# A change to a kernel

A Trainium2 kernel in raw Bass. Each change is traced through the code before it is run; then its result is given, and at the end why.

## The inputs

From the reference program:

~~~python
kernel_name = 'mk_recurrent_d1_jaxref_r8_2f67fb'
~~~

The reference program's inputs, by name, type and shape:

~~~text
L0_attn_x: float32 [4, 512, 128]
L0_attn_W_dkv: float32 [128, 32]
L0_attn_W_uk: float32 [32, 512]
L0_attn_W_uv: float32 [32, 512]
L0_attn_W_dq: float32 [128, 64]
L0_attn_W_uq: float32 [64, 512]
L0_attn_W_qr: float32 [64, 256]
L0_attn_W_kr: float32 [128, 32]
L0_attn_W_out: float32 [512, 128]
L0_attn_idx_wq: float32 [128, 256]
L0_attn_idx_wk: float32 [128, 64]
L0_attn_idx_w: float32 [4]
L0_attn_raw_delta: float32 [16]
L0_ffn_wqkv: float32 [2, 128, 1536]
L0_ffn_q_scale: float32 [2, 64]
L0_ffn_k_scale: float32 [2, 64]
L0_ffn_wo: float32 [2, 512, 128]
L0_ffn_ln_g: float32 [2, 128]
L0_ffn_ln_b: float32 [2, 128]
L0_ffn_w1: float32 [2, 128, 682]
L0_ffn_b1: float32 [2, 682]
L0_ffn_w2: float32 [2, 341, 128]
L0_ffn_b2: float32 [2, 128]
~~~

## The kernel

This version passes the check below. Parts that the changes do not touch are left out, as marked.

~~~python
from contextlib import ExitStack
import numpy as np
import concourse.bass as bass
from concourse import mybir
B, L, D = 4, 512, 128
P = 128
TILES = L // P
WIN = 64
NW_T = P // WIN
CKV, CQ, ROPE, HALF = 32, 64, 32, 16
HEADS, DH = 8, 64
IDX_HEADS = 4
TOPK = 96
FAR = TOPK - WIN
LAYERS = 2
INNER = HEADS * DH
HID = 341
HCH = [(0, 128), (128, 128), (256, HID - 256)]
PAIRS = HEADS // 2
SLOTS = 2 * WIN
# ... lines 21 to 24 left out
class Columns:
    def __init__(self):
        self.at, self.n = {}, 0
    def add(self, name, width):
        self.at[name] = (self.n, self.n + width)
        self.n += width
def layout():
# ... lines 32 to 41 left out
    for name, width in (("sel", 2 * P), ("mask_a", 3 * P)):
        r.add(name, width)
# ... lines 44 to 50 stand in the diff
        w.add(name, width)
    s = Columns()
    for name, width in (("uqT", HEADS * CQ), ("ukT", HEADS * CKV), ("uvT", HEADS * CKV), ("out", HEADS * D)):
        s.add(name, width)
    return c, r, w, s
def constants():
    c, r, _, _ = layout()
    a, rot = np.zeros((P, c.n), np.float32), np.zeros((P, r.n), np.float32)
    def put(name, v):
        to, at = (a, c.at) if name in c.at else (rot, r.at)
# ... lines 61 to 68 stand in the diff
    half = np.arange(0, DH, 2, dtype=np.float32)
    inv = (1.0 / np.float32(10000.0) ** (half / np.float32(DH))).astype(np.float32)
    fr = (t[:, None] * inv[None, :]).astype(np.float32).astype(np.float64)
    fr = np.concatenate([fr, fr], 1)
    base = (half.astype(np.float64) + 0.4 * DH) / (1.4 * DH)
# ... lines 74 to 82 stand in the diff
    sgn = np.where(p % ROPE < HALF, -1.0, 1.0)
    th = theta[p % HALF]
    col = np.arange(P)
# ... lines 86 to 101 left out
    row = np.arange(P) // HEADS
# ... lines 103 to 119 left out
        self.full, self.jobs, self.read = full, {}, None
    def start(self, pe, b, job, read, count):
        assert (b, job) not in self.jobs, (b, job)
        self.jobs[b, job] = len(self.jobs) + 1
        if self.read:
            pe.wait_ge(*self.read)
        self.read = read(b, count)
    def more(self, b, job):
        self.jobs[b, job] = len(self.jobs) + 1
    def nth(self, b, job):
        return self.jobs[b, job]
class Signal:
    def __init__(self, sem, a_pass):
        self.sem, self.a_pass = sem, a_pass
    def __call__(self, b, count):
        return self.sem, b * self.a_pass + count
class Signals:
    def __init__(self, make):
        def sem(name, a_pass):
            return Signal(make(name), a_pass)
# ... lines 140 to 151 left out
        self.hT_hi_ready = sem("hT_hi_ready", 4)
        self.sq_ready = sem("sq_ready", 16)
# ... lines 154 to 162 stand in the diff
        self.prob_ready = sem("prob_ready", 8)
        self.recip_ready = sem("recip_ready", 8)
# ... lines 165 to 168 left out
        self.sqh_ready = sem("sqh_ready", 2)
# ... lines 170 to 229 left out
def spin(nc, k, bank, count):
    for _ in range(count):
        nc.tensor.matmul(bank, k.spin_w, k.spin_x, start=True, stop=True)
def project(nc, b, k, scope):
    F, BF, U32 = mybir.dt.float32, mybir.dt.bfloat16, mybir.dt.uint32
    ALU, ACT, AX = mybir.AluOpType, mybir.ActivationFunctionType, mybir.AxisListType
    a, C, W = k.sems, k.C, k.W
    def sb(name, shape, dt=F):
        return k.sb(f"{name}_{b}", shape, dt, scope)
# ... lines 239 to 241 left out
    relu = sb("relu", [P, 2, 2, far_at[TILES]])
    qiT, kiT = sb("qiT", [P, 2, L]), sb("kiT", [P, L])
# ... lines 244 to 253 stand in the diff
    nmax = sb("nmax", [P, TILES, HEADS])
    rsum, rrec = sb("rsum", [P, TILES, HEADS]), sb("rrec", [P, TILES, HEADS])
    pT, oT = sb("pT", [P, 2, HEADS, P]), sb("oT", [P, PAIRS, L])
# ... lines 257 to 259 left out
    lnr, hn, rn, gl, hid = spare[:, 0, :], spare[:, 1, :], spare[:, 2, :], spare[:, 3:5, :], spare[:, 5:8, :]
    rX, rY, rZ, rW, rU = k.rX, k.rY, k.rZ, k.rW, k.rU
    def pair(n):
        return (k.X, rX) if n % 2 == 0 else (k.Y, rY)
    def half(par):
        return slice(DH * par, DH * par + DH)
# ... lines 266 to 282 stand in the diff
            mm = nc.tensor.matmul
            rZ.start(pe, b, "xnT", a.xnT_ready, 1)
# ... lines 285 to 291 stand in the diff
                for c in range(2):
                    last = mm(k.X[:, c, :], W("idxq", c * P, P), k.xnT[:, WIN:], start=True, stop=True)
                last.then_inc(rX.full, 1)
            def index_keys():
                pe.wait_ge(*a.xnT_ready(b, 1))
                rY.start(pe, b, "ki", a.ki_ready, 1)
                mm(k.Y[:, 0, :], W("idxk2"), k.xnT[:, WIN:], start=True, stop=True).then_inc(rY.full, 1)
            def index_scores(i, hp):
# ... lines 300 to 302 left out
                reg, r = pair(hp)
# ... lines 304 to 318 left out
            def latent_windows():
                pe.wait_ge(*a.xnT_ready(b, 1))
                rW.start(pe, b, "ckvs", a.ckvs_ready, 1)
                for i in range(TILES):
                    for w, weight in ((0, "dkv4"), (1, "dkv4"), (1, "kr4")):
                        at, to = i * P + WIN * w, 96 * i + 32 * w + (32 if weight == "kr4" else 0)
                        last = mm(k.Wb[:, to:to + 32], k.xnT[:, at:at + P], W(weight, 0, 32), start=True, stop=True)
                last.then_inc(rW.full, 1)
            def shifted(count):
# ... lines 328 to 356 stand in the diff
                if i == 0:
# ... lines 358 to 380 stand in the diff
                pe.wait_ge(*a.prob_normed(b, TILES * l + i + 1))
                for h in range(HEADS):
                    last = nc.tensor.transpose(k.Z[:, h // 4, (h % 4) * P:(h % 4 + 1) * P], S[:, i, h, :], C("ident"))
                last.then_inc(rZ.full, 1)
# ... lines 385 to 403 left out
                    last = mm(k.Ub[:, tile(i)], W("wo", (l * PAIRS + c) * D, D), oT[:, c, tile(i)],
                              start=(c == 0), stop=(c == PAIRS - 1))
                last.then_inc(rU.full, 1)
            def centre(l):
                rX.start(pe, b, f"centred{l}", a.hn_ready, l + 1)
                shifted(2 * l + 2)
                mm(k.X[:, 0, :], C("centre"), hT[:, WIN:], start=True, stop=True).then_inc(rX.full, 1)
# ... lines 411 to 417 stand in the diff
                r.start(pe, b, f"up{l}.{j}", a.hid_ready, 3 * l + j + 1)
                if j == 0:
# ... lines 420 to 423 left out
                mm(reg[0:n, 1, :], W("w1", l * 2 * HID + off, n), hn, start=True, stop=True).then_inc(r.full, 1)
            def down(l):
                rU.start(pe, b, f"down{l}", a.x2_ready, l + 1)
                for j, (off, n) in enumerate(HCH):
# ... lines 428 to 460 stand in the diff
            weigh_values(0, 1)
            prob_T(0, 2)
# ... lines 463 to 476 left out
            down(0)
# ... lines 478 to 519 stand in the diff
            project_heads(1, 1)
# ... lines 521 to 527 left out
        def _(sp):
            for l in range(LAYERS):
                for i in range(TILES):
                    sp.wait_ge(*a.v_ready(b, TILES * l + i + 1))
                    sp.dma_start(v[half(1), 0, i, :], v[half(0), 1, i, :]).then_inc(a.v_shifted.sem, 16)
                    if i + 1 < TILES:
                        sp.dma_start(v[half(0), 0, i + 1, :], v[half(1), 1, i, :]).then_inc(a.v_shifted.sem, 16)
# ... lines 535 to 538 left out
            sp.wait_ge(*a.far_idx_stored(b, 16 * GR))
# ... lines 540 to 546 stand in the diff
                if i >= 2:
                    pool.wait_ge(*a.far_idx_kept(b, i - 1))
                heads = relu[:, :, :, at].rearrange("p a b n -> p (a b) n")
                nc.gpsimd.tensor_tensor(heads, heads, W("idxw").unsqueeze(2).broadcast_to([P, IDX_HEADS, n]),
                                        ALU.mult).then_inc(a.pool_sum.sem, 1)
                pool.wait_ge(*a.pool_sum(b, 3 * (i - 1) + 1))
                nc.gpsimd.tensor_tensor(relu[:, 0, :, at], relu[:, 0, :, at], relu[:, 1, :, at], ALU.add).then_inc(a.pool_sum.sem, 1)
                pool.wait_ge(*a.pool_sum(b, 3 * (i - 1) + 2))
                c0 = n - P
                nc.gpsimd.tensor_tensor(score[:, i % 2, 0:n], relu[:, 0, 0, at], relu[:, 0, 1, at], ALU.add).then_inc(a.pool_sum.sem, 1)
                pool.wait_ge(*a.pool_sum(b, 3 * (i - 1) + 3))
                nc.gpsimd.tensor_tensor(score[:, i % 2, c0:n], score[:, i % 2, c0:n], C("far_mask"), ALU.add).then_inc(a.score_ready.sem, 1)
            def keep_x():
                nc.gpsimd.tensor_copy(k.x_in[:, :, :], k.x_next[:, :, :]).then_inc(a.x_kept.sem, 1)
            def rope_products():
# ... lines 562 to 575 stand in the diff
                                        rrec[:, i, :].unsqueeze(2).broadcast_to([P, HEADS, SLOTS]),
                                        ALU.mult).then_inc(a.prob_normed.sem, 1)
            add_parts(0, 0)
# ... lines 579 to 604 stand in the diff
            sum_heads(3)
# ... lines 606 to 608 left out
        def _(act):
            op = nc.scalar.activation
            act.wait_ge(rZ.full, rZ.nth(b, "xnT"))
            op(k.xnT[:, WIN:], k.Z[:, 0, :], ACT.Copy).then_inc(a.xnT_ready.sem, 1)
# ... lines 613 to 618 left out
            def relus(i, hp):
                reg, r = pair(hp)
                act.wait_ge(r.full, r.nth(b, f"idx{i}.{hp}"))
                op(relu[:, hp, :, far_at[i]:far_at[i + 1]], reg[:, :, 0:far_width(i)], ACT.Relu).then_inc(a.relu_ready.sem, 1)
            def shift_input():
                act.wait_ge(*a.xnT_ready(b, 1))
                op(hT[64:128, WIN:], k.xnT[64:128, WIN - 1:WIN - 1 + L], ACT.Copy).then_inc(a.hT_hi_ready.sem, 1)
            def shift_x1(l):
                act.wait_ge(*a.x1_ready(b, l + 1))
                op(hT[64:128, WIN:], x1[64:128, 0:L], ACT.Copy).then_inc(a.hT_hi_ready.sem, 1)
# ... lines 629 to 648 stand in the diff
                for h in range(HEADS):
                    last = op(S[:, i, h, :], reg[:, h // 4, (h % 4) * P:(h % 4 + 1) * P], ACT.Exp,
# ... lines 651 to 683 left out
            def rope_magnitude():
                act.wait_ge(rZ.full, rZ.nth(b, "kr"))
                op(k.soft_kr[:, :, :], k.Z, ACT.Abs).then_inc(a.kr_abs.sem, 1)
            def rope_exponential():
                act.wait_ge(*a.kr_abs(b, 1))
                op(k.soft_kr[:, :, :], k.soft_kr[:, :, :], ACT.Exp, scale=-1.0).then_inc(a.kr_exp.sem, 1)
            def rope_logarithm():
                act.wait_ge(*a.kr_exp(b, 1))
# ... lines 692 to 698 stand in the diff
            def inverse_std(l):
                act.wait_ge(*a.lnh_ready(b, l + 1))
                op(rn, lnr, ACT.Exp, scale=-0.5).then_inc(a.rstdh_ready.sem, 1)
            def gelu(l, j):
                off, n = HCH[j]
                reg, r = pair(j)
# ... lines 705 to 707 left out
                op(gl[0:n, j % 2, :], reg[0:n, 0, :], ACT.Gelu, bias=W("b1g", 3 * l + j, 1, rows=n)).then_inc(a.gelu_ready.sem, 1)
# ... lines 709 to 723 stand in the diff
            copy_v(0, 2)
# ... lines 725 to 744 left out
            rope_exponential()
# ... lines 746 to 762 stand in the diff
            relus(2, 0)
# ... lines 764 to 784 left out
        def _(dve):
            ve = nc.vector
            step = k.steps
            def link(ins):
                step[0] += 1
                ins.then_inc(a.dve_step, 1)
                dve.wait_ge(a.dve_step, step[0])
            link(ve.memset(x1[:, 0:1], 0.0))
            link(ve.memset(x2[:, 0:1], 0.0))
            def sum_heads(i):
                n, at = far_width(i), slice(far_at[i], far_at[i + 1])
                out = score[:, i % 2, 0:n]
                dve.wait_ge(*a.relu_ready(b, 2 * i + 2))
                link(ve.tensor_scalar(out, relu[:, 0, 0, at], W("idxw", 0, 1), None, ALU.mult))
                for h in range(1, IDX_HEADS):
                    link(ve.scalar_tensor_tensor(out, relu[:, h // 2, h % 2, at], W("idxw", h, 1), out, ALU.mult, ALU.add))
                link(ve.tensor_tensor(out, out, C("far_mask")[:, P - n:], ALU.add))
            def next_best(i, q):
                n, e = far_width(i), slice(8 * q, 8 * q + 8)
                out = score[:, i % 2, 0:n]
                if i and q == 0:
                    dve.wait_ge(*a.score_ready(b, i))
                link(ve.max(best[:, e], out))
                link(ve.max_index(idx_u[:, e], best[:, e], out))
                if q < FAR // 8 - 1:
                    link(ve.match_replace(out, best[:, e], out, -3.0e38))
            def keep_indices(i):
                link(ve.tensor_copy(idx_f[:, :], idx_u[:, :]))
                if i == 0:
                    link(ve.tensor_tensor(idx_f[:, :], idx_f[:, :], C("keep0"), ALU.mult))
                    link(ve.tensor_tensor(idx_f[:, :], idx_f[:, :], C("fill0"), ALU.add))
                link(ve.transpose(idx_t[:, :], idx_f[:, :]))
                ins = ve.tensor_copy(k.idx_h[:, i, :], idx_t[:, :])
                if i < TILES - 1:
                    ins.then_inc(a.far_idx_kept.sem, 1)
                    dve.wait_ge(*a.far_idx_kept(b, i + 1))
                else:
                    ins.then_inc(a.far_idx_ready.sem, 1)
            def shift_input():
                dve.wait_ge(*a.xnT_ready(b, 1))
                ve.tensor_copy(hT[0:64, WIN:], k.xnT[0:64, WIN:]).then_inc(a.hT_lo_ready.sem, 1)
            def shift_x1(l):
                dve.wait_ge(*a.x1_ready(b, l + 1))
                ve.tensor_copy(hT[0:64, WIN:], x1[0:64, 1:]).then_inc(a.hT_lo_ready.sem, 1)
# ... lines 829 to 858 stand in the diff
                ve.tensor_reduce(nmax[:, i, :], reg.rearrange("p a (h s) -> p (a h) s", h=4), AX.X, ALU.max,
# ... lines 860 to 863 left out
            def copy_o(l, i):
                dve.wait_ge(rW.full, rW.nth(b, f"o{l}.{i}"))
                ve.tensor_copy(oT[:, :, tile(i)], k.Wb.rearrange("p (c t) -> p c t", c=PAIRS)).then_inc(a.o_ready.sem, 1)
            def keep_windows():
                dve.wait_ge(rW.full, rW.nth(b, "ckvs"))
                rows = k.Wb[:, 0:TILES * 96].rearrange("p (i c) -> p i c", c=96)
# ... lines 870 to 897 left out
            def hidden(l, j):
                off, n = HCH[j]
                reg, r = pair(j)
                dve.wait_ge(r.full, r.nth(b, f"up{l}.{j} linear"))
                dve.wait_ge(*a.gelu_ready(b, 3 * l + j + 1))
                ve.scalar_tensor_tensor(hid[0:n, j, :], reg[0:n, 1, :], W("b1a", 3 * l + j, 1, rows=n),
                                        gl[0:n, j % 2, :], ALU.add, ALU.mult).then_inc(a.hid_ready.sem, 1)
            def add_hidden(l):
# ... lines 906 to 937 stand in the diff
            row_max(0, 2)
# ... lines 939 to 952 left out
            add_hidden(0)
# ... lines 954 to 991 stand in the diff
            row_max(1, 1)
            next_best(1, 3)
# ... lines 994 to 1022 left out
    a, C, W = k.sems, k.C, k.W
    def sb(name, shape, dt=F):
        return k.sb(f"{name}_{b}", shape, dt, scope)
# ... lines 1026 to 1028 left out
    rX, rY, rZ, rW, rU = k.rX, k.rY, k.rZ, k.rW, k.rU
    last_layer = LAYERS - 1
    def tile(i):
        return slice(i * P, (i + 1) * P)
# ... lines 1033 to 1165 left out
            def link(ins):
                step[0] += 1
                ins.then_inc(a.dve_step, 1)
                dve.wait_ge(a.dve_step, step[0])
# ... lines 1170 to 1232 left out
def attend(nc, b, k, scope):
    F, BF, FH = mybir.dt.float32, mybir.dt.bfloat16, mybir.dt.float16
    ALU, ACT, AX = mybir.AluOpType, mybir.ActivationFunctionType, mybir.AxisListType
    a, C, W = k.sems, k.C, k.W
    def sb(name, shape, dt=F):
        return k.sb(f"{name}_{b}", shape, dt, scope)
    QTR = FAR // RB
    NF = TILES * QTR
    COLS = SLOTS + P
    onehot = sb("onehot", [P, 2, TILES, RB * P], BF)
    KC, KA, KS = (sb(n, [P, 2, 8, GR, FAR]) for n in ("KC", "KA", "KS"))
    V, SC, PT = sb("V", [P, 2, 8, P]), sb("SC", [P, 2, 4, NW_T, COLS]), sb("PT", [P, 2, 4, NW_T, COLS])
# ... lines 1245 to 1248 left out
    def tile(i):
        return slice(i * P, (i + 1) * P)
    def quarter(q):
        return slice(32 * q, 32 * q + 32)
# ... lines 1253 to 1672 left out
def build(nc, x_d, const_d, rot_d, weights_d, setup_d, scratch, q_scratch, out_d):
    F, BF, FH, U32 = mybir.dt.float32, mybir.dt.bfloat16, mybir.dt.float16, mybir.dt.uint32
    ALU, ACT, AX = mybir.AluOpType, mybir.ActivationFunctionType, mybir.AxisListType
    cc, rr, ww, ss = layout()
    top = ExitStack()
    with top:
        def sb(name, shape, dt=F, ctx=top):
            return ctx.enter_context(nc.sbuf_tensor(name, shape, dt))
        def sem(name):
            return top.enter_context(nc.semaphore(name))
        consts = sb("consts", [P, cc.n])
# ... lines 1684 to 1687 left out
        x_in, x_next = sb("x_in", [P, TILES, D]), sb("x_next", [P, TILES, D])
# ... lines 1689 to 1691 left out
        soft_kr = sb("soft_kr", [P, 2, L])
# ... lines 1693 to 1695 left out
        def C(name, rows=P):
            kept, at = (consts, cc.at) if name in cc.at else (rots, rr.at)
            return kept[0:rows, at[name][0]:at[name][1]]
# ... lines 1699 to 1704 stand in the diff
        PS = top.enter_context(nc.psum_tensor("PS", [P, 8, 512], F))
        X, Y, Z, Wb, Ub = PS[:, 0:2, :], PS[:, 2:4, :], PS[:, 4:6, :], PS[:, 6, :], PS[:, 7, :]
        signals = Signals(sem)
        setup_ln, setup_pool = sem("setup_ln"), sem("setup_pool")
        heads_loaded, out_loaded = sem("heads_loaded"), sem("out_loaded")
        loaded, setup_pe, setup_act, setup_dve = (sem(n) for n in ("loaded", "setup_pe", "setup_act", "setup_dve"))
        with ExitStack() as scope:
# ... lines 1712 to 1717 left out
            with nc.Block() as block:
                @block.sync
                def _(sp):
                    def weights(first, last, signal):
                        lo, hi = ww.at[first][0], ww.at[last][1]
                        sp.dma_start(wts[:, lo:hi], weights_d[:, lo:hi]).then_inc(signal, 16)
                    weights("qks", "delta", loaded)
                    sp.dma_start(consts[:, :], const_d).then_inc(loaded, 16)
                    weights("w1", "w1", loaded)
                    sp.dma_start(setw[:, :], setup_d).then_inc(loaded, 16)
# ... lines 1728 to 1734 stand in the diff
                def _(pe):
# ... lines 1736 to 1742 left out
                    for l in range(LAYERS):
                        for j, (off, n) in enumerate(HCH):
                            for half in range(2):
                                at = (3 * l + j) * 2 + half
# ... lines 1747 to 1751 left out
                def _(act):
# ... lines 1753 to 1755 left out
                    nc.scalar.activation(sig[:, 1:2], sig[:, 0:1], ACT.Sin, bias=C("negpi"),
                                         scale=float(2 * np.pi)).then_inc(setup_act, 1)
# ... lines 1758 to 1764 left out
                def _(dve):
                    n = [0]
                    def link(ins):
                        n[0] += 1
                        ins.then_inc(setup_dve, 1)
                        dve.wait_ge(setup_dve, n[0])
# ... lines 1771 to 1795 left out
                    for l in range(LAYERS):
                        w1 = W("w1", l * 2 * HID, 2 * HID)
                        link(nc.vector.tensor_scalar(w1, w1, W("lng", l, 1), None, ALU.mult))
                        for j, (_, rows) in enumerate(HCH):
                            for half, name in enumerate(("b1a", "b1g")):
                                bias, at = W(name, 3 * l + j, 1, rows=rows), (3 * l + j) * 2 + half
# ... lines 1802 to 1807 left out
                    link(nc.vector.tensor_copy(m1[:, :], PS[0:CQ, 0, 0:HEADS * CKV]))
                    link(nc.vector.tensor_copy(mo[:, :, :], PS[:, 2, 0:2 * D].rearrange("p (a d) -> p a d", a=2)))
# ... lines 1810 to 1816 stand in the diff
        k.spin_x = consts[:, cc.at["mean_ones"][0]:cc.at["centre"][1]].bitcast(BF)
# ... lines 1818 to 1820 left out
        k.rX, k.rY, k.rZ, k.rW, k.rU, k.rS = (Region(sem(f"{r}_full")) for r in ("x", "y", "z", "w", "u", "scores"))
# ... lines 1822 to 1836 left out
def kernel(**inputs):
# ... lines 1838 to 1842 left out
    _, _, ww, ss = layout()
    consts, rots = constants()
    def rows(m, n=P):
        return np.concatenate([m, np.zeros((n - m.shape[0],) + m.shape[1:], np.float32)], 0) if m.shape[0] < n else m
    def swap(m, h):
        s = m.reshape(m.shape[:-1] + (-1, 2, h))
        return s[..., ::-1, :].reshape(m.shape)
    def col(m):
        return np.ascontiguousarray(m.T)
# ... lines 1852 to 1866 stand in the diff
        "qks": qks, "lng": col(f["ln_g"]), "lnb": col(f["ln_b"]),
        "b1a": np.concatenate([chunks(r[:HID]) for r in f["b1"]], 1),
# ... lines 1869 to 1872 left out
    weights = np.ascontiguousarray(np.concatenate([pieces[n] for n in ww.at], 1))
    def by_head(m, width):
        return m.reshape(m.shape[0], HEADS, width).transpose(2, 1, 0).reshape(width, -1)
    heads = {"uqT": by_head(g["W_uq"], DH), "ukT": by_head(g["W_uk"], DH), "uvT": by_head(g["W_uv"], DH),
# ... lines 1877 to 1889 left out
~~~

## The check

Each version is built for the chip and then run in the instruction-level simulator with its race detector on. The run must end, and the outputs must be finite and agree with the reference within bounds. A version can fail by a data race, a semaphore race, a deadlock, NaN or inf, wrong values, a read of memory that it has not written, or a refusal by the build. The simulator fills memory that was never written with NaN and refuses most reads of bytes that still belong to an earlier tile. The race detector takes semaphore waits and drains, with what follows from them, as order. Queue order serves between TensorE's matmuls and transposes, except in the row-tile case below; on another engine it does not order a compute instruction's write after an earlier compute instruction's read, whatever the distance. It also counts as data races, when nothing orders them, two engines on one PSUM bank and 32-partition quadrant, reads included; two matmuls from different row tiles of one tiling mode into one bank and quadrant; and two Pool instructions in which different Q7 cores both read or both write the same 16 partitions, the cores being counted from each operand's start partition. A wait on an engine's compute instruction covers its earlier compute instructions. Most reads of SBUF or PSUM bytes last written under another tensor's name are refused, padding included.

## Change 1, to the kernel above

~~~diff
--- before.py
+++ after.py
@@ -44,7 +44,7 @@
     w = Columns()
     for name, width in (("dkv4", 128), ("dq", CQ), ("kr4", 128), ("kr4p", 128), ("idxq", IDX_HEADS * DH),
                         ("idxk2", 128), ("qr", 256), ("qrp", 256), ("qkv", LAYERS * 3 * INNER),
-                        ("rot", LAYERS * 2 * INNER), ("wo", LAYERS * 4 * D), ("w1", LAYERS * 2 * HID),
+                        ("wo", LAYERS * 4 * D), ("w1", LAYERS * 2 * HID),
                         ("w2", LAYERS * 3 * D), ("qks", LAYERS * 4), ("lng", LAYERS), ("lnb", LAYERS),
                         ("b1a", LAYERS * 3), ("b1g", LAYERS * 3), ("b2", LAYERS), ("idxw", IDX_HEADS),
                         ("delta", 1)):
@@ -61,8 +61,8 @@
         to[:, at[name][0]:at[name][1]] = v
     p = np.arange(P)
     put("ident", np.eye(P))
-    put("half_ones", (p[:, None] // DH == np.arange(32)[None, :] // 16))
-    put("pick", (p[:, None] % 32 == 16 * (p[None, :] // DH)))
+    put("half_ones", (p[:, None] // 32 == np.arange(32)[None, :] // 8))
+    put("pick", (p[:, None] % 32 == 8 * (p[None, :] // 32)))
     put("mean_ones", 1.0 / D)
     put("centre", np.eye(P) - 1.0 / D)
     t = np.arange(L, dtype=np.float32)
@@ -74,9 +74,8 @@
     power = (t.astype(np.float64) - L // 2) / float(WIN // 2)
     sc = base[None, :] ** power[:, None]
     sc = np.concatenate([sc, sc], 1)
-    sg = np.where(np.arange(DH) < DH // 2, -1.0, 1.0)
-    for name, f in (("cos_q", np.cos(fr) * sc * 8.0), ("sin_q", np.sin(fr) * sc * 8.0 * sg),
-                    ("cos_k", np.cos(fr) / sc), ("sin_k", np.sin(fr) / sc * sg)):
+    for name, f in (("cos_q", np.cos(fr) * sc * 8.0), ("sin_q", np.sin(fr) * sc * 8.0),
+                    ("cos_k", np.cos(fr) / sc), ("sin_k", np.sin(fr) / sc)):
         put(name, np.tile(f.T, (2, 1)))
     theta = 1.0 / 10000.0 ** (2.0 * np.arange(HALF) / ROPE)
     theta = theta.astype(np.float32).astype(np.float64)
@@ -154,9 +153,11 @@
         self.clip_ready = sem("clip_ready", 4)
         self.lnn_ready = sem("lnn_ready", 4)
         self.rn_ready = sem("rn_ready", 4)
-        self.parts_ready = sem("parts_ready", 16)
+        self.turned_high = sem("turned_high", 8)
+        self.parts_ready = sem("parts_ready", 8)
         self.ab_ready = sem("ab_ready", 16)
-        self.normed = sem("normed", 16)
+        self.normed = sem("normed", 8)
+        self.strips_done = sem("strips_done", 8)
         self.v_ready = sem("v_ready", 8)
         self.v_shifted = sem("v_shifted", 224)
         self.max_ready = sem("max_ready", 8)
@@ -244,10 +245,10 @@
     score, best = sb("score", [P, 2, L]), sb("best", [P, FAR])
     idx_u, idx_f, idx_t = sb("idx_u", [P, FAR], U32), sb("idx_f", [P, FAR]), sb("idx_t", [P, FAR])
     hT = sb("hT", [P, WIN + L])
-    sq = sb("sq", [P, 4, L])
-    nrm = sb("nrm", [P, 2, L])
-    pa, pb = sb("pa", [P, 2, L]), sb("pb", [P, 2, L])
-    qT, kN = sb("qT", [P, PAIRS, L]), sb("kN", [P, PAIRS, WIN + L])
+    sq = sb("sq", [P, 2, 2, L])
+    nrm = sb("nrm", [P, L])
+    parts = sb("parts", [P, 2, 2, 2, L])
+    qT, kN = sb("qT", [P, 2, 2, L]), sb("kN", [P, 2, 2, WIN + L])
     v = sb("v", [P, NW_T, TILES, INNER])
     S = sb("S", [P, TILES, HEADS, SLOTS])
     latents, mags = sb("latents", [P, TILES, 2 * CKV])[:, :, :], sb("mags", [P, TILES, ROPE])[:, :, :]
@@ -266,17 +267,17 @@
     def tile(i):
         return slice(i * P, (i + 1) * P)
     def slot_of(h):
-        return PAIRS * (h % 2) + h // 2
+        return 4 * (h % 2) + 2 * (h // 4) + h // 2 % 2
     def quarter(j):
         return slice(32 * j, 32 * j + 32)
     K, Q = 0, 1
-    NQK = 2 * PAIRS
+    NQK = 4
     SHIFTS = 2 * TILES - 1
-    def part(n):
+    def group(n):
         return n // 2, n % 2
     def rotated(n):
-        c, which = part(n)
-        return kN[:, c, WIN:] if which == K else qT[:, c, :]
+        c, which = group(n)
+        return kN[:, c, :, WIN:] if which == K else qT[:, c, :, :]
     with nc.Block() as block:
         @block.tensor
         def _(pe):
@@ -285,7 +286,6 @@
             for i in range(TILES):
                 last = nc.tensor.transpose(k.Z[:, 0, tile(i)], k.xn[:, i, :], C("ident"))
             last.then_inc(rZ.full, 1)
-            spin(nc, k, k.Z[:, 1, :], 4)
             def index_queries():
                 pe.wait_ge(*a.xnT_ready(b, 1))
                 rX.start(pe, b, "qi", a.qi_ready, 1)
@@ -328,29 +328,33 @@
                 pe.wait_ge(*a.hT_lo_ready(b, count))
                 pe.wait_ge(*a.hT_hi_ready(b, count))
             def qk(l, n):
-                c, which = part(n)
-                at = (1 - which) * INNER + c * P
+                c, which = group(n)
+                at = l * 3 * INNER + (1 - which) * INNER + c * 2 * P
                 reg, r = pair(n)
                 r.start(pe, b, f"qk{l}.{n}", a.parts_ready, NQK * l + n + 1)
                 if n == 0:
                     shifted(2 * l + 1)
+                if NQK * l + n >= 2:
+                    pe.wait_ge(*a.sq_ready(b, 2 * (NQK * l + n - 1)))
                 if l == 0:
                     pe.wait_ge(k.heads_loaded, 16)
-                mm(reg[:, 0, :], W("qkv", l * 3 * INNER + at, P), hT[:, WIN:], start=True, stop=True)
-                mm(reg[:, 1, :], W("rot", l * 2 * INNER + at, P), hT[:, WIN:],
-                   start=True, stop=True).then_inc(r.full, 1)
+                for e in range(2):
+                    last = mm(reg[:, e, :], W("qkv", at + e * P, P), hT[:, WIN:], start=True, stop=True)
+                last.then_inc(r.full, 1)
             def square_sums(l, g):
                 rW.start(pe, b, f"ss{l}.{g}", a.clip_ready, 2 * l + g + 1)
-                pe.wait_ge(*a.sq_ready(b, NQK * l + 4 * g + 4))
-                for j in range(4):
-                    last = mm(k.Wb[quarter(j), :], C("half_ones"), sq[:, j, :], start=True, stop=True)
+                pe.wait_ge(*a.sq_ready(b, 2 * (NQK * l + 2 * g + 2)))
+                for e in range(2):
+                    for u in range(2):
+                        last = mm(k.Wb[quarter(2 * g + u), :], C("half_ones"), sq[:, u, e, :], start=(e == 0), stop=(e == 1),
+                                  skip_group_check=True)
                 last.then_inc(rW.full, 1)
-            def spread(l, g, p):
-                rZ.start(pe, b, f"rn{l}.{g}.{p}", a.normed, NQK * l + 4 * g + 2 * p + 2)
+            def spread(l, g):
+                rZ.start(pe, b, f"rn{l}.{g}", a.normed, NQK * l + 2 * g + 2)
                 pe.wait_ge(*a.rn_ready(b, 2 * l + g + 1))
-                for e in range(2):
-                    j = 2 * p + e
-                    last = mm(k.Z[:, e, :], C("pick")[quarter(j), :], nrm[quarter(j), g, :], start=True, stop=True)
+                for u in range(2):
+                    rows = quarter(2 * g + u)
+                    last = mm(k.Z[:, u, :], C("pick")[rows, :], nrm[rows, :], start=True, stop=True)
                 last.then_inc(rZ.full, 1)
             def values(l, i):
                 rU.start(pe, b, f"v{l}.{i}", a.v_ready, TILES * l + i + 1)
@@ -358,23 +362,29 @@
                     shifted(2 * l + 1)
                 mm(k.Ub, hT[:, WIN + i * P:WIN + (i + 1) * P], W("qkv", l * 3 * INNER + 2 * INNER, INNER),
                    start=True, stop=True).then_inc(rU.full, 1)
-            def scores(l, i, cs):
+            def scores(l, i, m):
                 reg, r = pair(i)
-                pe.wait_ge(*a.normed(b, NQK * l + 2 * cs[-1] + 2))
-                if 0 in cs:
+                if m == 0:
                     r.start(pe, b, f"s{l}.{i}", a.prob_ready, TILES * l + i + 1)
                     for par in range(2):
                         mm(reg[:, par, :].rearrange("p (c s) -> p c s", c=PAIRS), C("ident_bf").bitcast(BF),
                            C("mask_f0" if i == 0 else "mask_f").bitcast(BF).unsqueeze(1).broadcast_to([P, PAIRS, SLOTS]),
                            start=True, stop=False, skip_group_check=True)
-                for c in cs:
-                    for w in range(NW_T):
-                        t0 = i * P + w * WIN
-                        for par in range(2):
-                            last = mm(reg[64 * w:64 * w + 64, par, c * P:(c + 1) * P],
-                                      qT[half(par), c, t0:t0 + WIN], kN[half(par), c, t0:t0 + SLOTS],
-                                      start=False, stop=True, skip_group_check=True)
-                if PAIRS - 1 in cs:
+                    pe.wait_ge(*a.normed(b, NQK * (l + 1)))
+                else:
+                    pe.wait_ge(*a.strips_done(b, TILES * l + i + 1))
+                for c in range(2):
+                    for e in range(2):
+                        for w in range(NW_T):
+                            t0 = i * P + w * WIN
+                            for par in range(2):
+                                strip = quarter(2 * m + par)
+                                last = mm(reg[64 * w:64 * w + 64, par, (2 * c + m) * P:(2 * c + m + 1) * P],
+                                          qT[strip, c, e, t0:t0 + WIN], kN[strip, c, e, t0:t0 + SLOTS],
+                                          start=False, stop=(e == 1), skip_group_check=True)
+                if m == 0:
+                    last.then_inc(a.strips_done.sem, 1)
+                else:
                     last.then_inc(r.full, 1)
             def prob_T(l, i):
                 rZ.start(pe, b, f"t{l}.{i}", a.pT_ready, TILES * l + i + 1)
@@ -411,7 +421,7 @@
             def variance(l):
                 rY.start(pe, b, f"var{l}", a.lnh_ready, l + 1)
                 pe.wait_ge(*a.sqh_ready(b, l + 1))
-                mm(k.Y[:, 0, :], C("mean_ones"), sq[:, 0, :], start=True, stop=True).then_inc(rY.full, 1)
+                mm(k.Y[:, 0, :], C("mean_ones"), sq[:, 0, 0, :], start=True, stop=True).then_inc(rY.full, 1)
             def up(l, j):
                 off, n = HCH[j]
                 reg, r = pair(j)
@@ -428,33 +438,28 @@
                     pe.wait_ge(*a.hid_ready(b, 3 * l + j + 1))
                     last = mm(k.Ub, W("w2", (l * 3 + j) * D, D, rows=n), hid[0:n, j, :], start=(j == 0), stop=(j == 2))
                 last.then_inc(rU.full, 1)
+            spin(nc, k, k.Z[:, 1, :], 4)
             qk(0, 0)
             qk(0, 1)
+            square_sums(0, 0)
             qk(0, 2)
             qk(0, 3)
-            qk(0, 4)
-            square_sums(0, 0)
-            qk(0, 5)
-            qk(0, 6)
-            qk(0, 7)
-            spread(0, 0, 0)
+            spread(0, 0)
             square_sums(0, 1)
-            spread(0, 0, 1)
             values(0, 0)
-            spread(0, 1, 0)
+            spread(0, 1)
             values(0, 1)
-            spread(0, 1, 1)
-            scores(0, 0, (0, 1))
-            scores(0, 0, (2, 3))
+            scores(0, 0, 0)
+            scores(0, 0, 1)
             values(0, 2)
-            scores(0, 1, (0, 1))
-            scores(0, 1, (2, 3))
+            scores(0, 1, 0)
+            scores(0, 1, 1)
             values(0, 3)
-            scores(0, 2, (0, 1))
-            scores(0, 2, (2, 3))
+            scores(0, 2, 0)
+            scores(0, 2, 1)
             prob_T(0, 0)
-            scores(0, 3, (0, 1))
-            scores(0, 3, (2, 3))
+            scores(0, 3, 0)
+            scores(0, 3, 1)
             weigh_values(0, 0)
             prob_T(0, 1)
             index_queries()
@@ -478,42 +483,36 @@
             index_scores(0, 0)
             index_scores(0, 1)
             qk(1, 0)
+            values(1, 0)
             qk(1, 1)
-            values(1, 0)
+            square_sums(1, 0)
             qk(1, 2)
+            values(1, 1)
             qk(1, 3)
-            qk(1, 4)
-            square_sums(1, 0)
-            qk(1, 5)
-            values(1, 1)
-            qk(1, 6)
-            qk(1, 7)
-            spread(1, 0, 0)
+            spread(1, 0)
             square_sums(1, 1)
             index_scores(1, 0)
-            spread(1, 0, 1)
             index_scores(1, 1)
             index_scores(2, 0)
-            spread(1, 1, 0)
+            spread(1, 1)
             index_scores(2, 1)
             index_scores(3, 0)
-            spread(1, 1, 1)
             index_scores(3, 1)
-            scores(1, 0, (0, 1))
-            scores(1, 0, (2, 3))
+            scores(1, 0, 0)
+            scores(1, 0, 1)
             values(1, 2)
-            scores(1, 1, (0, 1))
-            scores(1, 1, (2, 3))
+            scores(1, 1, 0)
+            scores(1, 1, 1)
             latent_pair()
-            scores(1, 2, (0, 1))
+            scores(1, 2, 0)
             values(1, 3)
             latent_windows()
-            scores(1, 2, (2, 3))
+            scores(1, 2, 1)
             prob_T(1, 0)
-            scores(1, 3, (0, 1))
+            scores(1, 3, 0)
             prob_T(1, 1)
             weigh_values(1, 0)
-            scores(1, 3, (2, 3))
+            scores(1, 3, 1)
             project_heads(1, 0)
             weigh_values(1, 1)
             prob_T(1, 2)
@@ -540,7 +539,7 @@
         @block.gpsimd
         def _(pool):
             nc.gpsimd.memset(v[half(0), 0, 0, :], 0.0)
-            nc.gpsimd.memset(kN[:, :, 0:WIN], 0.0)
+            nc.gpsimd.memset(kN[:, :, :, 0:WIN], 0.0)
             def sum_heads(i):
                 n, at = far_width(i), slice(far_at[i], far_at[i + 1])
                 pool.wait_ge(*a.relu_ready(b, 2 * i + 2))
@@ -562,14 +561,17 @@
                 pool.wait_ge(*a.kr_soft(b, 1))
                 pool.wait_ge(*a.o_ready(b, TILES))
                 nc.gpsimd.tensor_tensor(pprod[:, :, :], k.soft_kr[:, :, :], k.C2("tab_a", L), ALU.mult).then_inc(a.pool_prod.sem, 1)
-            def rope_sums(done, count):
-                pool.wait_ge(*done(b, count))
+            def rope_sums():
+                pool.wait_ge(*a.ab_ready(b, 16))
                 pool.wait_ge(*a.pool_prod(b, 1))
                 nc.gpsimd.tensor_tensor(k.kb4[:, WIN:], pprod[:, 0, :], pprod[:, 1, :], ALU.add).then_inc(a.krT_ready.sem, 1)
                 pool.wait_ge(*a.krT_ready(b, 1))
             def add_parts(l, n):
+                pool.wait_ge(*a.turned_high(b, NQK * l + n + 1))
                 pool.wait_ge(*a.parts_ready(b, NQK * l + n + 1))
-                nc.gpsimd.tensor_tensor(rotated(n), pa[:, n % 2, :], pb[:, n % 2, :], ALU.add).then_inc(a.ab_ready.sem, 1)
+                turned, made = rotated(n), parts[:, n % 2, :, :, :]
+                nc.gpsimd.tensor_tensor(turned[:, 0, :], made[:, 0, 0, :], made[:, 1, 1, :], ALU.subtract).then_inc(a.ab_ready.sem, 1)
+                nc.gpsimd.tensor_tensor(turned[:, 1, :], made[:, 1, 0, :], made[:, 0, 1, :], ALU.add).then_inc(a.ab_ready.sem, 1)
             def norm_probs(l, i):
                 pool.wait_ge(*a.recip_ready(b, TILES * l + i + 1))
                 nc.gpsimd.tensor_tensor(S[:, i, :, :], S[:, i, :, :],
@@ -579,26 +581,18 @@
             add_parts(0, 1)
             add_parts(0, 2)
             add_parts(0, 3)
-            add_parts(0, 4)
-            add_parts(0, 5)
-            add_parts(0, 6)
-            add_parts(0, 7)
             keep_x()
             norm_probs(0, 0)
             norm_probs(0, 1)
             norm_probs(0, 2)
             norm_probs(0, 3)
             add_parts(1, 0)
+            rope_products()
             add_parts(1, 1)
             add_parts(1, 2)
-            rope_products()
+            sum_heads(1)
             add_parts(1, 3)
-            add_parts(1, 4)
-            add_parts(1, 5)
-            add_parts(1, 6)
-            sum_heads(1)
-            add_parts(1, 7)
-            rope_sums(a.ab_ready, 16)
+            rope_sums()
             sum_heads(2)
             norm_probs(1, 0)
             norm_probs(1, 1)
@@ -629,20 +623,24 @@
             def shift_x2(l):
                 act.wait_ge(*a.x2_ready(b, l + 1))
                 op(hT[64:128, WIN:], x2[64:128, 0:L], ACT.Copy).then_inc(a.hT_hi_ready.sem, 1)
-            def squares(l, n):
+            def squares(l, n, e):
                 reg, r = pair(n)
-                act.wait_ge(r.full, r.nth(b, f"qk{l}.{n}"))
-                if n >= 4:
+                if e == 0:
+                    act.wait_ge(r.full, r.nth(b, f"qk{l}.{n}"))
+                else:
+                    act.wait_ge(*a.turned_high(b, NQK * l + n + 1))
+                if n >= 2:
                     act.wait_ge(rW.full, rW.nth(b, f"ss{l}.0"))
                 elif l:
                     act.wait_ge(rW.full, rW.nth(b, f"ss{l - 1}.1"))
                     act.wait_ge(rY.full, rY.nth(b, f"var{l - 1}"))
-                op(sq[:, n % 4, :], reg[:, 0, :], ACT.Square).then_inc(a.sq_ready.sem, 1)
+                op(sq[:, n % 2, e, :], reg[:, e, :], ACT.Square).then_inc(a.sq_ready.sem, 1)
             def inverse_norms(l, g):
                 act.wait_ge(*a.clip_ready(b, 2 * l + g + 1))
-                op(nrm[:, g, :], nrm[:, g, :], ACT.Ln).then_inc(a.lnn_ready.sem, 1)
+                rows = nrm[half(g), :]
+                op(rows, rows, ACT.Ln).then_inc(a.lnn_ready.sem, 1)
                 act.wait_ge(*a.lnn_ready(b, 2 * l + g + 1))
-                op(nrm[:, g, :], nrm[:, g, :], ACT.Exp, scale=-0.5).then_inc(a.rn_ready.sem, 1)
+                op(rows, rows, ACT.Exp, scale=-0.5).then_inc(a.rn_ready.sem, 1)
             def exps(l, i):
                 reg, r = pair(i)
                 act.wait_ge(*a.max_ready(b, TILES * l + i + 1))
@@ -692,7 +690,7 @@
                 op(k.soft_kr[:, :, :], k.soft_kr[:, :, :], ACT.Ln, bias=1.0).then_inc(a.kr_log.sem, 1)
             def square_centred(l):
                 act.wait_ge(rX.full, rX.nth(b, f"centred{l}"))
-                op(sq[:, 0, :], k.X[:, 0, :], ACT.Square).then_inc(a.sqh_ready.sem, 1)
+                op(sq[:, 0, 0, :], k.X[:, 0, :], ACT.Square).then_inc(a.sqh_ready.sem, 1)
             def log_variance(l):
                 act.wait_ge(rY.full, rY.nth(b, f"var{l}"))
                 op(lnr, k.Y[:, 0, :], ACT.Ln, bias=C("eps")).then_inc(a.lnh_ready.sem, 1)
@@ -709,15 +707,15 @@
             def exp_ln_table():
                 nc.scalar.preload_act_table_set("natural_log_exp_and_others")
             shift_input()
-            squares(0, 0)
-            squares(0, 1)
-            squares(0, 2)
-            squares(0, 3)
-            squares(0, 4)
-            squares(0, 5)
+            squares(0, 0, 0)
+            squares(0, 0, 1)
+            squares(0, 1, 0)
+            squares(0, 1, 1)
+            squares(0, 2, 0)
+            squares(0, 2, 1)
             inverse_norms(0, 0)
-            squares(0, 6)
-            squares(0, 7)
+            squares(0, 3, 0)
+            squares(0, 3, 1)
             inverse_norms(0, 1)
             copy_v(0, 0)
             copy_v(0, 1)
@@ -746,17 +744,17 @@
             relus(0, 0)
             shift_x2(0)
             relus(0, 1)
-            squares(1, 0)
             rope_logarithm()
-            squares(1, 1)
+            squares(1, 0, 0)
+            squares(1, 0, 1)
             copy_v(1, 0)
-            squares(1, 2)
-            squares(1, 3)
-            squares(1, 4)
-            squares(1, 5)
+            squares(1, 1, 0)
+            squares(1, 1, 1)
+            squares(1, 2, 0)
+            squares(1, 2, 1)
             inverse_norms(1, 0)
-            squares(1, 6)
-            squares(1, 7)
+            squares(1, 3, 0)
+            squares(1, 3, 1)
             relus(1, 0)
             inverse_norms(1, 1)
             relus(1, 1)
@@ -829,30 +827,29 @@
             def shift_x2(l):
                 dve.wait_ge(*a.x2_ready(b, l + 1))
                 ve.tensor_copy(hT[0:64, WIN:], x2[0:64, 1:]).then_inc(a.hT_lo_ready.sem, 1)
-            def sine_part(l, n):
+            def turned(l, n, e):
                 reg, r = pair(n)
-                _, which = part(n)
-                sin = ("sin_k", "sin_q")[which]
+                c, which = group(n)
+                return ve.scalar_tensor_tensor(parts[:, n % 2, e, :, :], reg[:, e, :].unsqueeze(1).broadcast_to([P, 2, L]),
+                                               W("qks", 4 * l + 2 * (1 - which) + e, 1), k.trig("kq"[which]),
+                                               ALU.mult, ALU.mult)
+            def high_parts(l, n):
+                reg, r = pair(n)
                 dve.wait_ge(r.full, r.nth(b, f"qk{l}.{n}"))
                 if NQK * l + n >= 2:
-                    dve.wait_ge(*a.ab_ready(b, NQK * l + n - 1))
-                link(ve.scalar_tensor_tensor(pb[:, n % 2, :], reg[:, 1, :], W("qks", 4 * l + 2 * (1 - which) + 1, 1), C(sin),
-                                             ALU.mult, ALU.mult))
-            def cosine_part(l, n):
-                reg, r = pair(n)
-                _, which = part(n)
-                cos = ("cos_k", "cos_q")[which]
-                dve.wait_ge(*a.sq_ready(b, NQK * l + n + 1))
-                ve.scalar_tensor_tensor(pa[:, n % 2, :], reg[:, 0, :], W("qks", 4 * l + 2 * (1 - which), 1), C(cos),
-                                        ALU.mult, ALU.mult).then_inc(a.parts_ready.sem, 1)
+                    dve.wait_ge(*a.ab_ready(b, 2 * (NQK * l + n - 1)))
+                turned(l, n, 1).then_inc(a.turned_high.sem, 1)
+            def low_parts(l, n):
+                dve.wait_ge(*a.sq_ready(b, 2 * (NQK * l + n) + 1))
+                turned(l, n, 0).then_inc(a.parts_ready.sem, 1)
             def clip(l, g):
                 dve.wait_ge(rW.full, rW.nth(b, f"ss{l}.{g}"))
-                ve.tensor_scalar(nrm[:, g, :], k.Wb, 1.0e-24, None, ALU.max).then_inc(a.clip_ready.sem, 1)
+                ve.tensor_scalar(nrm[half(g), :], k.Wb[half(g), :], 1.0e-24, None, ALU.max).then_inc(a.clip_ready.sem, 1)
             def normalise(l, n):
-                g, j = n // 4, n % 4
-                dve.wait_ge(*a.ab_ready(b, NQK * l + n + 1))
-                dve.wait_ge(rZ.full, rZ.nth(b, f"rn{l}.{g}.{j // 2}"))
-                ve.tensor_tensor(rotated(n), rotated(n), k.Z[:, j % 2, :], ALU.mult).then_inc(a.normed.sem, 1)
+                dve.wait_ge(*a.ab_ready(b, 2 * (NQK * l + n + 1)))
+                dve.wait_ge(rZ.full, rZ.nth(b, f"rn{l}.{n // 2}"))
+                ve.tensor_tensor(rotated(n), rotated(n), k.Z[:, n % 2, :].unsqueeze(1).broadcast_to([P, 2, L]),
+                                 ALU.mult).then_inc(a.normed.sem, 1)
             def row_max(l, i):
                 reg, r = pair(i)
                 dve.wait_ge(r.full, r.nth(b, f"s{l}.{i}"))
@@ -906,32 +903,20 @@
                 dve.wait_ge(rU.full, rU.nth(b, f"down{l}"))
                 ve.scalar_tensor_tensor(x2[:, 1:], k.Ub, W("b2", l, 1), x1[:, 1:], ALU.add, ALU.add).then_inc(a.x2_ready.sem, 1)
             shift_input()
-            sine_part(0, 0)
-            cosine_part(0, 0)
-            sine_part(0, 1)
-            cosine_part(0, 1)
-            sine_part(0, 2)
-            cosine_part(0, 2)
-            sine_part(0, 3)
-            cosine_part(0, 3)
-            sine_part(0, 4)
+            high_parts(0, 0)
+            low_parts(0, 0)
+            high_parts(0, 1)
+            low_parts(0, 1)
+            high_parts(0, 2)
             clip(0, 0)
-            cosine_part(0, 4)
-            sine_part(0, 5)
-            cosine_part(0, 5)
-            sine_part(0, 6)
-            cosine_part(0, 6)
-            sine_part(0, 7)
+            low_parts(0, 2)
+            high_parts(0, 3)
             normalise(0, 0)
+            clip(0, 1)
             normalise(0, 1)
-            clip(0, 1)
+            low_parts(0, 3)
             normalise(0, 2)
             normalise(0, 3)
-            cosine_part(0, 7)
-            normalise(0, 4)
-            normalise(0, 5)
-            normalise(0, 6)
-            normalise(0, 7)
             row_max(0, 0)
             row_max(0, 1)
             recips(0, 0)
@@ -954,38 +939,26 @@
             shift_x2(0)
             sum_heads(0)
             next_best(0, 0)
-            sine_part(1, 0)
-            cosine_part(1, 0)
-            sine_part(1, 1)
-            cosine_part(1, 1)
+            high_parts(1, 0)
+            low_parts(1, 0)
             rope_softplus()
-            sine_part(1, 2)
-            cosine_part(1, 2)
-            sine_part(1, 3)
-            cosine_part(1, 3)
-            sine_part(1, 4)
+            high_parts(1, 1)
+            low_parts(1, 1)
+            high_parts(1, 2)
             next_best(0, 1)
-            cosine_part(1, 4)
-            sine_part(1, 5)
             clip(1, 0)
-            cosine_part(1, 5)
+            low_parts(1, 2)
             next_best(0, 2)
-            sine_part(1, 6)
+            high_parts(1, 3)
             next_best(0, 3)
-            cosine_part(1, 6)
-            sine_part(1, 7)
             normalise(1, 0)
+            clip(1, 1)
+            low_parts(1, 3)
             normalise(1, 1)
-            clip(1, 1)
-            cosine_part(1, 7)
+            keep_indices(0)
             normalise(1, 2)
+            next_best(1, 0)
             normalise(1, 3)
-            keep_indices(0)
-            normalise(1, 4)
-            normalise(1, 5)
-            next_best(1, 0)
-            normalise(1, 6)
-            normalise(1, 7)
             next_best(1, 1)
             row_max(1, 0)
             next_best(1, 2)
@@ -1699,6 +1672,9 @@
         def C2(tab, width):
             s = cc.at[tab + "_c"][0]
             return consts[:, s:s + 2 * width].rearrange("p (a t) -> p a t", a=2)
+        def trig(name):
+            s = cc.at["cos_" + name][0]
+            return consts[:, s:s + 2 * L].rearrange("p (a t) -> p a t", a=2)
         def W(name, lo=0, width=None, r0=0, rows=P):
             s = ww.at[name][0] + lo
             return wts[r0:r0 + rows, s:(ww.at[name][1] if width is None else s + width)]
@@ -1728,7 +1704,7 @@
                     sp.dma_start(rots[:, :], rot_d).then_inc(loaded, 16)
                     sp.dma_start(x_next[:, :, :], x_d[0:1, :, :].rearrange("a (i p) d -> p (a i) d", p=P)).then_inc(loaded, 16)
                     weights("dkv4", "qrp", loaded)
-                    weights("qkv", "rot", heads_loaded)
+                    weights("qkv", "qkv", heads_loaded)
                     weights("wo", "wo", out_loaded)
                     weights("w2", "w2", out_loaded)
                 @block.tensor
@@ -1810,7 +1786,7 @@
         nc.all_engine_barrier()
         k = Core()
         k.sb, k.C, k.W, k.PS, k.X, k.Y, k.Z, k.Wb, k.Ub = sb, C, W, PS, X, Y, Z, Wb, Ub
-        k.x_next, k.C2, k.soft_kr = x_next, C2, soft_kr
+        k.x_next, k.C2, k.trig, k.soft_kr = x_next, C2, trig, soft_kr
         k.heads_loaded, k.out_loaded = heads_loaded, out_loaded
         k.xn, k.stats, k.mv, k.rstd = xn, stats, mv, rstd
         k.spin_w = C("mean_ones").bitcast(BF)[:, 0:P]
@@ -1852,15 +1828,16 @@
     def chunks(m):
         return rows(m, 3 * P).reshape(3, P).T
     qs, ks = f["q_scale"], f["k_scale"]
-    qks = np.stack([np.concatenate([s, s]) for l in range(LAYERS)
-                    for s in (qs[l], swap(qs[l], 32), ks[l], swap(ks[l], 32))], 1)
+    qks = np.stack([np.tile(s[32 * e:32 * e + 32], 4) for l in range(LAYERS) for s in (qs[l], ks[l]) for e in range(2)], 1)
+    def by_half(w):
+        heads = w[:, :2 * INNER].reshape(D, 4, 4, 2, 32).transpose(0, 1, 3, 2, 4).reshape(D, 2 * INNER)
+        return np.concatenate([heads, w[:, 2 * INNER:]], 1)
     pieces = {
         "dkv4": np.concatenate([g["W_dkv"]] * 4, 1), "dq": g["W_dq"],
         "kr4": np.concatenate([g["W_kr"]] * 4, 1), "kr4p": np.concatenate([swap(g["W_kr"], HALF)] * 4, 1),
         "idxq": g["idx_wq"], "idxk2": np.concatenate([g["idx_wk"]] * 2, 1),
         "qr": rows(g["W_qr"]), "qrp": rows(swap(g["W_qr"], HALF)),
-        "qkv": np.concatenate(list(f["wqkv"]), 1),
-        "rot": np.concatenate([swap(w[:, :2 * INNER], 32) for w in f["wqkv"]], 1),
+        "qkv": np.concatenate([by_half(w) for w in f["wqkv"]], 1),
         "wo": np.concatenate([w.reshape(PAIRS, P, D).transpose(1, 0, 2).reshape(P, -1) for w in f["wo"]], 1),
         "w1": np.concatenate(list(f["w1"]), 1),
         "w2": np.concatenate([rows(w, 3 * P).reshape(3, P, D).transpose(1, 0, 2).reshape(P, -1) for w in f["w2"]], 1),
~~~

### Trace

1. The hunks in order.
 - Layout: the "rot" columns leave `wts`.
 - Constants: `half_ones`, `pick`, and the sine tables without sign.
 - Signals: `turned_high` 8 and `strips_done` 8 are new; `parts_ready` and `normed` become 8.
 - Buffers: `sq` [P,2,2,L], `nrm` [P,L], `parts` replaces `pa`/`pb`, `qT`/`kN` are regrouped.
 - `slot_of`, `group`, `rotated`; the `spin` call moves.
 - PE: `qk`, `square_sums` (Wb), `spread` (Z), `scores` (X/Y), `variance`, call order.
 - Pool: the memset, `add_parts`, `rope_sums`, order. ACT: `squares`, `inverse_norms`, `square_centred`, order. DVE: `high_parts`/`low_parts`, `clip`, `normalise`, order.
 - Build: `trig`, the qkv load. Host: `qks`, `by_half`.

2. Data layout. `by_half` reshapes 1024 columns to (4 groups, 4 heads, 2 halves, 32) and puts half ahead of head. `at` = l·1536 + (1-which)·512 + c·256, plus e·128, then yields half e of heads 4c..4c+3, one per 32-partition strip. For `scores`, strip 2m+par is head 4c+2m+par, stored at bank par, place 2c+m. `slot_of` gives 4·(h%2)+2·(h//4)+h//2%2, which is the same place. The users of `slot_of` in `weigh_values` are left out.

3. Rotation. `parts[:, n%2, e, 0/1]` holds half e times its scale times cos/sin. Pool forms low·cos − high·sin and high·cos + low·sin, which is the rotation with an unsigned sine. The tables repeat with period 32 in the partition (`fr` and `sc` are doubled, then tiled twice), so every strip matches. `qks` column 4l+2(1-which)+e selects q for Q and k for K, tiled four times. `trig` assumes that `sin_x` follows `cos_x` in `consts`; the layout lines are left out, so this is not shown.

4. Norms. `half_ones` sums strip s into rows 8s..8s+7 of a quarter. The two e matmuls accumulate with `start=(e == 0)`. Does the interleaved start for u=1 wipe u=0's bits? The PSUM page of the Trainium skill clears per bank and written quadrant, and u=0 and u=1 write different quadrants, so the sums survive. `pick` reads row 8·strip of quarter 2g+u and spreads it to that strip. `normalise` uses `Z[:, n%2]` with n = 2g+u. `clip` reads and writes only `half(g)`, and exactly those quarters are written.

5. Row tiles. `scores` uses K=32 strips: m=0 writes strips 0 and 1 to banks par 0 and 1, m=1 writes strips 2 and 3 into the same banks. Could strips 0 and 2 overlap in one bank and quadrant? The last m=0 matmul does `last.then_inc(a.strips_done.sem, 1)` and m=1 opens with `strips_done(b, TILES*l+i+1)`: 1 for (0,0), 7 for (1,2), 8 for (1,3). Matmuls complete in order, so that increment covers them all. Within one m, par separates the banks. The next tile's m=0 in the same region follows `r.start`, which waits on `prob_ready`. `spread(l,1)` reuses Z banks with strips 2 and 3 after `normed(4l+2)`, so it is ordered after `spread(l,0)`. Operands at partition 96 were already used by the former `spread`.

6. ACT against DVE on X/Y. DVE reads bank e=1 first (`high_parts`), while ACT squares e=0. ACT then waits `turned_high` N+1 before e=1, and DVE waits `sq_ready` 2N+1 before e=0. No bank is shared at one time. Refill: `qk` n=2 waits `parts_ready` 1 and `sq_ready` 2, so both readers of both banks are finished; at n=3 the counts are 2 and 4. For N=4, `sq_ready` 6 is already met, and the region's last user is an index score, waited through `relu_ready`.

7. The mask matmuls now precede the `normed` wait. Does ACT still read X bank 1 for `qk0.2`? PE passed `square_sums(0, 1)` with `sq_ready` 8 earlier, and `r.start` waits `parts_ready` 3, which covers `high_parts` too. For layer 1, `square_sums(1, 1)` waited 16. Closed.

8. Buffer reuse. `parts` slot n%2 is rewritten after `ab_ready` 2(N-1): N=2 waits 2, N=7 waits 12, both adds of n-2. `sq` for n>=2 waits `ss{l}.0`; for layer 1 n<2 it waits `ss0.1` and `var0`. Layer 1 `nrm` is clipped after a PE sum that follows both old spreads. `rotated` in layer 1 is written after parts of a `qk` that PE issued behind all layer 0 scores. The memset of `kN[:, :, :, 0:WIN]` precedes all adds on Pool, and the scores wait for `normed`, hence `ab_ready`, hence the memset.

9. Deadlock, layer 0. `squares(0,2,1)` needs `turned_high` 3; DVE's `high_parts(0,2)` needs `ab_ready` 2, from `add_parts(0,0)`. `normalise(0,0)` needs `spread(0,0)`, which needs `inverse_norms(0,0)` after clip 1, earlier on DVE. `clip(0,1)` needs `sq_ready` 8, whose last square needs `high_parts(0,3)`, also earlier. `normalise(0,3)` needs `ab_ready` 8, hence `low_parts(0,3)`, which stands before `normalise(0,2)`. No cycle.

10. Layer 1. Pool's `sum_heads(1)` now stands before `add_parts(1,3)` and waits `relu_ready` 4, so it needs `relus(1,1)`, behind `inverse_norms(1,1)`, behind `clip(1,1)`. That clip follows `normalise(1,0)`, needing `ab_ready` 10 and `spread(1,0)`. `squares(1,3,1)` needs `high_parts(1,3)`, whose `ab_ready` 12 is `add_parts(1,1)`. `index_scores(1,1)` takes Y after `parts_ready` 8, which is `low_parts(1,3)`, with `sq_ready` 15 already reachable. DVE then takes `normalise(1,2)` (14), `next_best(1,0)` (`score_ready` 1) and `normalise(1,3)` (16, after `sum_heads(1)`). All resolve. `rope_products` needs `kr_soft`, from `rope_softplus` behind `low_parts(1,0)`; that needs `rope_logarithm`, now ahead of `squares(1,0,0)`. PE's `values(1,1)` needs `copy_v(1,0)`, reachable after `turned_high` 5.

11. Legality and space. The DVE operation has one PSUM input, broadcast over two, and SBUF tables. `normalise` again has one PSUM input. Pool touches SBUF only, all operands from partition 0. Space: `parts` grows 8 KiB, `nrm` falls 2, `wts` falls 8. The load `weights("qkv", "qkv", heads_loaded)` covers the columns that remain. The moved `spin` passes only definitions, so its queue place is unchanged.

12. Nothing found fails. The riskiest new access is the second strip pair into a bank that the first pair just wrote, closed by `pe.wait_ge(*a.strips_done(b, TILES * l + i + 1))`. What remains are unseen lines: the column order behind `trig` and the users of `slot_of`. The forecast is a pass.

Verdict before the run: it passes the check (chance of passing: 87 in 100).

### Result

The version passed the check.

## Why change 1 passed

A near version failed with a data race:

~~~text
PsumBankConflict: PSUM bank conflict (core 0): PE WRITE(PS) and the earlier PE WRITE(PS) both use PSUM bank 0, partitions 0-31, and nothing orders them: the earlier instruction is PE instruction #65 and engine PE is only synchronized with PE instructions through #55. PSUM collision: two Tensor Engine matmuls from different row tiles (stationary operands at SBUF partitions 0 and 64, tiling mode 32x64) write the same PSUM bank quadrant (partitions 0-63 and 0-63) without ordering. The PE array runs different row tiles of one tiling mode concurrently; on trn2 this is NRT error 1004 (PSUM_COLLISION) at 4 or more fp32 columns per matmul and silently wrong sums at 1-2 columns.
[cut]
~~~

From that version to this one (the hunks that bear on the fault; 2 others are left out):

~~~diff
--- before.py
+++ after.py
@@ -158,4 +158,5 @@
         self.ab_ready = sem("ab_ready", 16)
         self.normed = sem("normed", 8)
+        self.strips_done = sem("strips_done", 8)
         self.v_ready = sem("v_ready", 8)
         self.v_shifted = sem("v_shifted", 224)
@@ -362,8 +363,7 @@
                 mm(k.Ub, hT[:, WIN + i * P:WIN + (i + 1) * P], W("qkv", l * 3 * INNER + 2 * INNER, INNER),
                    start=True, stop=True).then_inc(rU.full, 1)
-            def scores(l, i, cs):
+            def scores(l, i, m):
                 reg, r = pair(i)
-                pe.wait_ge(*a.normed(b, NQK * l + 2 * cs[-1] + 2))
-                if 0 in cs:
+                if m == 0:
                     r.start(pe, b, f"s{l}.{i}", a.prob_ready, TILES * l + i + 1)
                     for par in range(2):
@@ -371,15 +371,19 @@
                            C("mask_f0" if i == 0 else "mask_f").bitcast(BF).unsqueeze(1).broadcast_to([P, PAIRS, SLOTS]),
                            start=True, stop=False, skip_group_check=True)
-                for c in cs:
-                    for m in range(2):
-                        for e in range(2):
-                            for w in range(NW_T):
-                                t0 = i * P + w * WIN
-                                for par in range(2):
-                                    strip = quarter(2 * m + par)
-                                    last = mm(reg[64 * w:64 * w + 64, par, (2 * c + m) * P:(2 * c + m + 1) * P],
-                                              qT[strip, c, e, t0:t0 + WIN], kN[strip, c, e, t0:t0 + SLOTS],
-                                              start=False, stop=(e == 1), skip_group_check=True)
-                if 1 in cs:
+                    pe.wait_ge(*a.normed(b, NQK * (l + 1)))
+                else:
+                    pe.wait_ge(*a.strips_done(b, TILES * l + i + 1))
+                for c in range(2):
+                    for e in range(2):
+                        for w in range(NW_T):
+                            t0 = i * P + w * WIN
+                            for par in range(2):
+                                strip = quarter(2 * m + par)
+                                last = mm(reg[64 * w:64 * w + 64, par, (2 * c + m) * P:(2 * c + m + 1) * P],
+                                          qT[strip, c, e, t0:t0 + WIN], kN[strip, c, e, t0:t0 + SLOTS],
+                                          start=False, stop=(e == 1), skip_group_check=True)
+                if m == 0:
+                    last.then_inc(a.strips_done.sem, 1)
+                else:
                     last.then_inc(r.full, 1)
             def prob_T(l, i):
~~~

The weakest place is `scores`. Each head half is a 32-row product: `strip = quarter(2 * m + par)` puts operands at partitions 0 and 64 for par 0, and at 32 and 96 for par 1. Both strips of one par write bank `reg[:, par]`, in the same 64-partition output blocks.

The near version looped `for m in range(2)` inside one call, with no wait between the strips. Its message names stationary operands at 0 and 64, mode 32x64, bank 0: likely the m=0 and m=1 matmuls of par 0 in X. The rule comes from the message and the check. The Trainium skill's PSUM page agrees: different row tiles may not write one bank at once, and software must synchronise them.

This version gives each m its own call. The last m=0 matmul does `last.then_inc(a.strips_done.sem, 1)`, and m=1 opens with `pe.wait_ge(*a.strips_done(b, TILES * l + i + 1))`. A wait on one compute instruction covers earlier compute instructions on its engine, so every m=0 write is finished. Within one m, par keeps the two strips in different banks. The old kernel used 64-row `half(par)` operands, so each row tile had its own bank.

The trace in hindsight. Step 5 decided it: it asked whether strips 0 and 2 overlap in one bank and closed the question with `strips_done`, whose values 1, 7 and 8 recount correctly. Steps 2, 3, 6 and 10 lean on left-out lines: the `slot_of` users, the column order behind `trig`, the `relu_ready` wait and the `kr_soft` producer. The pass settles these for the simulator: the values agree and nothing deadlocks. Chip behaviour was not run.

To carry over. When a contraction is split into smaller row strips, list which strips write each PSUM bank and quadrant, and find a completion wait or a drain between any two different row tiles of one tiling mode there. Separate banks or one shared row tile need no such wait.
